# A change to a kernel

A Trainium2 kernel in raw Bass. Each change is traced through the code before it is run; then its result is given, and at the end why.

## The inputs

From the reference program:

~~~python
kernel_name = 'mk_gnn_resnorm_d4_gnn_r8_5e785b'
~~~

The reference program's inputs, by name, type and shape:

~~~text
x: float32 [1024, 512]
src: int32 [32768]
dst: int32 [32768]
L0_gnn_weight: float32 [512, 512]
L0_gnn_bias: float32 [512]
L1_gnn_W1: float32 [512, 512]
L1_gnn_b1: float32 [512]
L1_gnn_W2: float32 [512, 512]
L1_gnn_b2: float32 [512]
L1_gnn_W3: float32 [512, 512]
L1_gnn_b3: float32 [512]
L2_gnn_Wq: float32 [512, 512]
L2_gnn_bq: float32 [512]
L2_gnn_Wk: float32 [512, 512]
L2_gnn_bk: float32 [512]
L2_gnn_Wv: float32 [512, 512]
L2_gnn_bv: float32 [512]
L3_gnn_W1: float32 [512, 512]
L3_gnn_b1: float32 [512]
L3_gnn_W2: float32 [512, 512]
L3_gnn_b2: float32 [512]
~~~

## The kernel

This version passes the check below. Parts that the changes do not touch are left out, as marked.

~~~python
from contextlib import ExitStack
import concourse.bass as bass
from concourse import mybir
ALU = mybir.AluOpType
ACT = mybir.ActivationFunctionType
AX = mybir.AxisListType
F32 = mybir.dt.float32
F32R = mybir.dt.float32r
BF16 = mybir.dt.bfloat16
I32 = mybir.dt.int32
I16 = mybir.dt.int16
U16 = mybir.dt.uint16
P = 128
# ... lines 14 to 27 left out
HALF = 4
ZEROED = 5
def gnn_kernel(nc, x, src, dst, w0, b0, w1, b1, w2, b2, w3, b3, wq, bq, wk, bk, wv, bv, v1, c1, v2, c2, out):
    N, D = x.shape
    E = src.shape[0]
    NB = N // P
    FB = D // P
# ... lines 35 to 42 left out
    with ExitStack() as ctx:
# ... lines 44 to 49 left out
        def at(name, start, shape, dt):
            return nc.alloc_sbuf_tensor_at(name, shape, dt, offset=start)
# ... lines 52 to 56 left out
        def sem(name):
            return ctx.enter_context(nc.semaphore(name))
        W = D * FB * 4
        at_adj = region(NB * N * 4)
        adj = at("adj", at_adj, [P, NB, N], F32R)
# ... lines 62 to 67 left out
        wfold = at("wfold", r0, [P, FB, D], F32)
        mfold = at("mfold", r0 + W, [P, FB, D], F32)
# ... lines 70 to 75 left out
        rest_l1 = at("rest_l1", r1, [P, NB, N], F32R)
        v1_sb = at("v1_sb", r1, [P, FB, D], F32)
        v2_sb = at("v2_sb", r1 + W, [P, FB, D], F32)
        xt = at("xt", r1 + 2 * W, [P, FB, N], F32)
        y3_hi = at("y3_hi", r1 + 2 * W, [P, NB, D], F32R)
        r2 = region(4 * W)
# ... lines 82 to 85 left out
        w2_sb = at("w2_sb", r2, [P, FB, D], F32)
        w3_sb = at("w3_sb", r2 + W, [P, FB, D], F32)
        w1t = at("w1t", r2 + 2 * W, [P, FB, D], F32)
        w12t = at("w12t", r2 + 3 * W, [P, FB, D], F32)
# ... lines 90 to 102 stand in the diff
        r3 = region(4 * W)
        xw = at("xw", r3, [P, NB, D], F32)
        edge_rows = at("edge_rows", r3 + 2 * W, [G, 2, GE], I32)
        bits = at("bits", r3 + 2 * W + 4096, [G, 2, GE], I32)
# ... lines 107 to 111 left out
        link = at("link", r3 + 2 * W, [P, NB, N], BF16)
        deg_row = at("deg_row", r3 + 2 * W, [1, N], F32)
        fours = at("fours", r3 + 2 * W + N * 4, [P, HALF, N], U16)
# ... lines 115 to 126 stand in the diff
        edge_key = at("edge_key", at_keys, [P, 2, CPG * G], F32)
        bqk_rows = at("bqk_rows", at_keys, [P, 2, D], F32)
# ... lines 129 to 136 left out
        at_folds = region(3 * D * 4)
        fold1 = at("fold1", at_folds, [P, D], F32)
        fold2 = at("fold2", at_folds + D * 4, [P, D], F32)
# ... lines 140 to 145 stand in the diff
        dinv_kept = nc.dram_tensor("dinv_kept", [1, N], F32, kind="Internal").ap()
        ident = sb("ident", [P, P], F32)
# ... lines 148 to 168 left out
        dinv = sb("dinv", [P, 2, NB], F32)
# ... lines 170 to 178 left out
        bank = ctx.enter_context(nc.psum_tensor("bank", [P, 8, 512], F32))
# ... lines 180 to 182 left out
        w_in = {k: sem("w_in_" + k) for k in ("q", "k", "2", "3", "1", "v", "v1", "v2")}
# ... lines 184 to 200 left out
        wqk_in, bqk_in = sem("wqk_in"), sem("bqk_in")
        dots_set = sem("dots_set")
        u_kept, u_in = sem("u_kept"), sem("u_in")
        unit_done = sem("unit_done")
        unit_out = sem("unit_out")
# ... lines 206 to 220 left out
        deg_set, dinv_set = sem("deg_set"), sem("dinv_set")
        hi_set, lo_set = sem("hi_set"), sem("lo_set")
        hs_done = sem("hs_done")
        act_out, dve_out = sem("act_out"), sem("dve_out")
# ... lines 225 to 227 left out
        masks_set = sem("masks_set")
        m_summed, wv_summed, xt_summed, tt_summed = sem("m_summed"), sem("wv_summed"), sem("xt_summed"), sem("tt_summed")
# ... lines 230 to 235 stand in the diff
        probs_set = sem("probs_set")
        probs_turned = sem("probs_turned")
# ... lines 238 to 248 left out
        UNITS = x_t[:4] + sum((along[n] for n in range(5)), []) + [("bT", 0, 0)] + along[5]
        UNITS += each("m") + along[6] + along[7]
        UNITS += [("bw", 0, 0)] + each("w12") + [("g", 0, 0)] + each("wf")
        NU = len(UNITS)
# ... lines 253 to 286 left out
        def unit_bank(n):
            if n == NU - 1:
                return bank[:, HALF + 3, :]
            return bank[:, n % 4 + (HALF if n <= UA else 0), :]
# ... lines 291 to 297 stand in the diff
            return (act_out if who == "A" else dve_out), n
# ... lines 299 to 311 stand in the diff
        taken_at, taken = {}, {"A": 0, "D": 0}
        for part in PARTS:
            who = "A" if part[2] == "M1" else "D"
            taken[who] += 2 if part[2] == "M5" else 1
# ... lines 316 to 337 stand in the diff
            return w.rearrange("(c p) n -> p c n", p=P)
        @block.sync
        def _(sp):
# ... lines 341 to 348 left out
            sp.dma_start(wq_sb[:], wview(wq)).then_inc(w_in["q"], 16)
            sp.dma_start(wk_sb[:], wview(wk)).then_inc(w_in["k"], 16)
            for n, b in enumerate((b1, b2)):
                sp.dma_start(brow[n * FB:(n + 1) * FB, :], b.rearrange("(c p) -> c p", p=P)).then_inc(cols_in, 16)
            for t, b in ((bias0, b0), (bias3, b3), (biasv, bv), (biasc1, c1)):
                sp.dma_start(t[:], b.partition_broadcast(P)).then_inc(rows_in, 16)
            sp.dma_start(w1_sb[:], wview(w1)).then_inc(w_in["1"], 16)
            sp.wait_ge(unit_done, upto["wqT"])
# ... lines 357 to 363 stand in the diff
            for n, t in enumerate((fold1, fold2)):
                sp.dma_start(t[:], fold_rows[n, :].partition_broadcast(P)).then_inc(fold_in, 16)
            sp.wait_ge(row_out, 1)
            sp.dma_start(degrees_kept[:], deg_row[0:1, :]).then_inc(deg_kept, 16)
            sp.wait_ge(deg_kept, 16)
            sp.dma_start(degs[:, 1, :], degrees_kept[0, :].rearrange("(j p) -> p j", p=P),
# ... lines 370 to 387 stand in the diff
            sp.dma_start(v2_sb[:], wview(v2)).then_inc(w_in["v2"], 16)
            sp.dma_start(biasc2[:], c2.partition_broadcast(P)).then_inc(rows_in, 16)
# ... lines 390 to 392 left out
            for n, cols in enumerate((low_cols, high_cols)):
                sp.wait_ge(normed, 4 * NB + n)
                sp.dma_start(out[N - P:N, cols], xs[:, NB - 1, cols]).then_inc(stored, 16)
            sp.wait_ge(stored, 16 * (NB + 1))
        @block.gpsimd
        def _(pool):
            chain = [0]
            def then(ins):
                chain[0] += 1
                ins.then_inc(pool_set, 1)
                pool.wait_ge(pool_set, chain[0])
# ... lines 404 to 442 left out
            nc.gpsimd.tensor_tensor(dinv[:, 1, :], degs[:, 1, :], mhalf[:], ALU.pow).then_inc(dinv_set, 1)
            inverse_roots(HALF, NB)
            for j in range(NB):
                pool.wait_ge(lo_set, NB + j + 1)
# ... lines 447 to 459 stand in the diff
            def masks(m):
                if m >= 2:
                    pool.wait_ge(peak_set, m - 1)
                then(nc.gpsimd.tensor_scalar(mask[:, m % 2, :], count[:, TILES[m], 0:N], 1.0, None, ALU.min))
                nc.gpsimd.tensor_scalar(away[:, m % 2, :], mask[:, m % 2, :], -1.0, -NEG,
                                        ALU.add, ALU.mult).then_inc(masks_set, 1)
# ... lines 466 to 472 stand in the diff
                pool.wait_ge(rr_set, j + 1)
                nc.gpsimd.tensor_tensor(xs[:, j, :], xs[:, j, :], biasv[:], ALU.add).then_inc(mix_biased, 1)
# ... lines 475 to 481 left out
            for m in range(NB):
                j = TILES[m]
# ... lines 484 to 490 stand in the diff
            def piece(m):
                n, k = ORDER[m]
                kind, f, h = UNITS[n]
                to = unit_bank(n)
                if k == 0 and n >= 4:
                    pe.wait_ge(unit_out, n - 3 if n < NU - 1 else UA + 1)
# ... lines 497 to 499 left out
                cols = slice(k * P, (k + 1) * P)
                rows = slice(f * P, (f + 1) * P)
# ... lines 502 to 593 left out
            def turn_links(h):
# ... lines 595 to 598 left out
                to = bank[:, HALF + h % 3, :].bitcast(BF16)
# ... lines 600 to 605 left out
                piece(m)
            for h in range(NB):
# ... lines 608 to 631 stand in the diff
                for n in ks:
                    k = order[n]
                    pe.wait_ge(lo_set, lo_from + n + 1)
                    for f in range(FB):
                        if n == 0:
                            bank_free(s, f)
                        to = bank[:, HALF * (s % 2) + f, :]
# ... lines 639 to 645 left out
            def cols_steps(s, mat, y, lo_from, more=None, order=range(NB)):
                for ks in (range(HALF), range(HALF, NB)):
                    for half in range(2):
                        cols_part(s + half, ks, mat, y, lo_from, more, order)
            def part_taken(part):
                who, n = taken_at[part]
                pe.wait_ge(act_parts if who == "A" else dve_parts, n)
            def bank_free(s, b):
                if s == 0:
                    if b == 0:
                        pe.wait_ge(counted, 1)
# ... lines 657 to 674 stand in the diff
                    pe.wait_ge(*freed(s - 2, b))
            def by_cols(g):
                return lambda k, j: g[:, k, j * P:(j + 1) * P]
            def weight_step(s, half, g, w, g_from):
# ... lines 679 to 690 stand in the diff
            def degree_row(first):
                pe.wait_ge(cols_set, 1)
                for half in range(2):
# ... lines 694 to 696 left out
            def turn_step(s, half, norms):
                for f in range(FB):
                    bank_free(s, f)
                    for b in range(HALF):
                        j = HALF * half + b
                        pe.wait_ge(normed, norms + j + 1)
                        mm = pe.transpose(bank[:, HALF * (s % 2) + f, b * P:(b + 1) * P],
                                          xs[:, j, f * P:(f + 1) * P], ident[:])
                    mm.then_inc(hs_done, 1)
# ... lines 706 to 721 left out
            rows_step(1, sym, ya, 0, before={NB - 1: load_big})
            big = big_at_pe[0]
# ... lines 724 to 772 stand in the diff
                    pe.wait_ge(xt_summed, right_at[m])
                if of == "s" and m == "M1":
                    pe.wait_ge(dve_parts, taken_at["t", 1, "M2"][1])
                elif of == "s" and m == "M2":
# ... lines 777 to 783 stand in the diff
                            mm = pe.matmul(to[:, i * D // 2:(i + 1) * D // 2], b[:, k, rows], a[:, k, :],
                                           start=k == 0, stop=k == 1)
                else:
# ... lines 787 to 792 stand in the diff
                    for part in PARTS[BEFORE_SCORES:BEFORE_SCORES + HALF]:
                        part_taken(part)
# ... lines 795 to 800 left out
            def mix(m):
# ... lines 802 to 804 left out
                for j in range(NB):
# ... lines 806 to 816 stand in the diff
                for m in ("M1", "M2", "M6"):
                    part("s", n, m)
# ... lines 819 to 828 left out
            for m in range(4, NB):
                mix(m)
                if m < 6:
# ... lines 832 to 844 stand in the diff
                pe.wait_ge(rest_set, 2)
                layer3([adj, rest_l3])
        @block.scalar
        def _(act):
            def copy_unit(n):
                kind, f, h = UNITS[n]
                at_bank = unit_bank(n)
# ... lines 852 to 865 left out
                else:
                    to = {"wqT": wqt, "wkT": wkt, "xw": xw, "w1T": w1t, "w12": w12t,
# ... lines 868 to 875 left out
            def far_one_hots(slot, n, before):
                act.wait_ge(apart_set, before + 1)
                nc.scalar.activation(lo_far[:, slot], apart[:, n], ACT.Relu,
                                     scale=-1.0, bias=ones[:, 0:1]).then_inc(act_hot_set, 1)
# ... lines 880 to 940 left out
            def copy_cols(s, half, to, bias=None):
                for f in range(FB):
                    act.wait_ge(hs_done, s * HALF + f + 1)
                    at_bank = bank[:, HALF * (s % 2) + f, :]
                    to_f = to[:, f, half * D:(half + 1) * D]
                    if bias is None:
                        nc.scalar.copy(to_f, at_bank).then_inc(act_out, 1)
                    else:
                        nc.scalar.activation(to_f, at_bank, ACT.Identity, bias=bias[:, f:f + 1]).then_inc(act_out, 1)
            def high(y, k, of):
                nc.scalar.activation(y[0][:, k, :], of, ACT.Copy, scale=dinv[:, 1, k:k + 1]).then_inc(hi_set, 1)
            act.wait_ge(dinv_set, 1)
# ... lines 953 to 972 stand in the diff
                nc.scalar.activation(score[:, m % 4, :], score[:, m % 4, :], ACT.Exp, bias=peak[:, 1, t:t + 1],
                                     accum_out=esum[:, 0, t:t + 1]).then_inc(probs_set, 1)
            def copy_probs(m):
# ... lines 976 to 978 left out
                nc.scalar.copy(probt[:, m % 2, :, :].rearrange("p j q -> p (j q)"),
                               bank[:, HALF:HALF + 2, :].rearrange("p a b -> p (a b)")).then_inc(probt_set, 1)
# ... lines 981 to 990 stand in the diff
            first_part("s", 1)
# ... lines 992 to 1013 left out
            first_part("h", 1)
            for m in range(NB):
                k = PAIRS[m]
# ... lines 1017 to 1024 stand in the diff
            chain = [0]
            def then(ins):
                chain[0] += 1
                ins.then_inc(dve_set, 1)
                dve.wait_ge(dve_set, chain[0])
# ... lines 1030 to 1095 left out
            with dve.Fori(0, rounds) as r:
# ... lines 1097 to 1112 left out
                for n in range(G - BODY, G):
                    if n % HALF == 0:
                        places = places_at(n)
# ... lines 1116 to 1123 stand in the diff
            for h in range(NB):
                V.tensor_scalar(link[:, h, :], count[:, h, 0:N], 1.0, None, ALU.min).then_inc(link_set, 1)
# ... lines 1126 to 1158 left out
            def residual(n, s, of_bias, scale):
                added(n, s, of_bias, scale)
                dve.wait_ge(*freed(s, n % HALF))
                moments(n)
            def normalise(n):
                j = tile_of(n)
                dve.wait_ge(rstd_set, n + 1)
                V.tensor_scalar(xs[:, j, :], xs[:, j, :], mv[:, j, 0:1], rstd[:, j:j + 1],
                                ALU.subtract, ALU.mult).then_inc(normed, 1)
            def make_rest(rest, turn):
                for h in range(NB):
# ... lines 1170 to 1173 left out
                    ins = V.tensor_tensor(rest[:, h, own], rest[:, h, own].bitcast(F32), ident[:], ALU.add)
# ... lines 1175 to 1182 left out
            big = dve.value_load(flags[0:1, 4:5], min_val=0, max_val=1)
# ... lines 1184 to 1205 left out
            dve.wait_ge(wqk_in, 32)
            dve.wait_ge(bqk_in, 32)
            for n, (w, to) in enumerate(((wk_rows, tb), (wq_rows, ucol))):
                for k in range(FB):
                    V.tensor_tensor_reduce(out=w[:, k, :], in0=w[:, k, :], in1=bqk_rows[:, n, :], scale=SCALE, scalar=0.0,
                                           op0=ALU.mult, op1=ALU.add, accum_out=to[:, k:k + 1]).then_inc(dots_set, 1)
            dve.wait_ge(dots_set, 2 * FB)
            V.tensor_tensor_reduce(out=wq_rows[:, 0, :], in0=bqk_rows[:, 0, :], in1=bqk_rows[:, 1, :], scale=SCALE,
# ... lines 1214 to 1235 stand in the diff
                to, own = block_of(of, n, to), block_of(of, n, own)
                if f is not None and of == "t":
                    ins = V.scalar_tensor_tensor(out=to, in0=at_bank, scalar=tb[:, f + n:f + n + 1], in1=own,
                                                 op0=ALU.add, op1=ALU.add)
                else:
                    ins = V.tensor_tensor(to, at_bank, own, ALU.add)
                ins.then_inc(dve_parts, 1)
            def own_done(of, n, m, more=0):
                dve.wait_ge(dve_parts, taken_at[of, n, m][1] + more)
            def m2(of, n):
                who, count_ = taken_at[of, n, "M1"]
                dve.wait_ge(act_parts, count_)
                add_part(of, n, "M2", "C11", "C12", 0)
            def m6(of, n):
                add_part(of, n, "M6", "C12", "C12")
            def m7(of, n):
# ... lines 1252 to 1255 left out
            def m5(of, n):
                own_done(of, n, "M7")
                add_part(of, n, "M5", "C22", "C21")
                add_part(of, n, "M5", "C12", "C12")
            def m3(of, n):
                own_done(of, n, "M5")
# ... lines 1262 to 1267 stand in the diff
                    then(V.tensor_tensor_reduce(out=fold2[:], in0=xs[:, j, :], in1=urow[:], scale=1.0, scalar=0.0,
                                                op0=ALU.mult, op1=ALU.add, accum_out=rr[:, j:j + 1]))
                    V.tensor_scalar(rr[:, j:j + 1], rr[:, j:j + 1], c0[:], None, ALU.add).then_inc(rr_set, 1)
# ... lines 1271 to 1284 stand in the diff
                step("t", 0)
                step("t", 1)
                if step is not m6:
# ... lines 1288 to 1297 left out
            def mask_scores(m):
# ... lines 1299 to 1303 left out
                then(V.tensor_tensor_reduce(out=row, in0=row, in1=away[:, m % 2, :],
                                            scale=1.0, scalar=-3.0e38, op0=ALU.add, op1=ALU.max,
# ... lines 1306 to 1365 left out
            def hidden_at(m):
                k = PAIRS[m]
                own_done("h", k % HALF // 2, "M4" if k < HALF else "M3")
                V.tensor_tensor(hidden[:, m % 4, :], wide[:, k, :], biasc1[:], ALU.add).then_inc(hidden_set, 1)
            def hidden_low(m):
                k = PAIRS[m]
                dve.wait_ge(hi_set, 5 * NB + m + 1)
                then(V.tensor_scalar(hidden[:, m % 4, :], hidden[:, m % 4, :], dinv[:, 1, k:k + 1], 0.0,
# ... lines 1374 to 1394 stand in the diff
                m6("h", n)
                m7("h", n)
                m5("h", n)
# ... lines 1398 to 1404 left out
                hidden_at(4 * n + 3)
# ... lines 1406 to 1422 stand in the diff
            V.tensor_scalar(veps[:, j:j + 1], mv[:, j, 1:2], EPS, None, ALU.add).then_inc(var_set, 1)
            dve.wait_ge(rstd_set, 4 * NB)
            for cols in (low_cols, high_cols):
                V.tensor_scalar(xs[:, j, cols], xs[:, j, cols], mv[:, j, 0:1], rstd[:, j:j + 1],
                                ALU.subtract, ALU.mult).then_inc(normed, 1)
# ... lines 1428 to 1444 left out
~~~

## The check

Each version is built for the chip and then run in the instruction-level simulator with its race detector on. The run must end, and the outputs must be finite and agree with the reference within bounds. A version can fail by a data race, a semaphore race, a deadlock, NaN or inf, wrong values, a read of memory that it has not written, or a refusal by the build. The simulator fills memory that was never written with NaN and refuses most reads of bytes that still belong to an earlier tile.

## Change 1, to the kernel above

~~~diff
--- before.py
+++ after.py
@@ -90,13 +90,12 @@
         ya = (at("ya_hi", r2, [P, NB, D], F32R), at("ya_lo", r2 + 2 * W, [P, NB, D], F32R))
         rows_a = at("rows_a", r2 + 2 * W, [P, NB, D], F32)
         wk_rows = at("wk_rows", r2 + 2 * W, [P, FB, D], F32)
-        wq_rows = at("wq_rows", r2 + 3 * W, [P, FB, D], F32)
-        gt1 = at("gt1", r2, [P, NB, FB, P], F32)
+        gt1 = at("gt1", r2, [P, FB, N], F32)
+        dinv_row1 = at("dinv_row1", r2 + 3 * W, [P, N], F32)
         gt3 = at("gt3", r2, [P, FB, N], F32)
         score = at("score", r2, [P, 4, N], F32)
         away = at("away", r2 + 4 * N * 4, [P, 2, N], F32)
         mask = at("mask", r2 + 6 * N * 4, [P, 2, N], BF16)
-        wv_sums = at("wv_sums", r2 + 2 * N * 4, [P, 3, 2, D // 2], F32)
         m_sums = at("m_sums", r0, [P, 3, 2, D // 2], F32)
         tt_sums = at("tt_sums", r0, [P, 3, 2, D], F32)
         xt_sums = at("xt_sums", r1, [P, 3, 2, D], F32)
@@ -115,12 +114,17 @@
         twos = at("twos", r3 + 2 * W + N * 12, [P, 2, N], U16)
         col_sums = at("col_sums", r3 + 2 * W + N * 4, [P, N], F32)
         yb = (at("yb_hi", r3, [P, NB, D], F32R), at("yb_lo", r3 + 2 * W, [P, NB, D], F32R))
-        rows_b = at("rows_b", r3 + 2 * W, [P, NB, D], F32)
+        gt1_sums = at("gt1_sums", r3, [P, 3, 2, D], F32)
+        rows_b = at("rows_b", r3, [P, NB, D], F32)
+        ya1 = (at("ya1_hi", r3 + 2 * W, [P, NB, D], F32R), at("ya1_lo", r2 + 2 * W, [P, NB, D], F32R))
+        yb1 = (at("yb1_hi", r2, [P, NB, D], F32R), at("yb1_lo", r3, [P, NB, D], F32R))
         vv = at("vv", r3, [P, NB, D], F32)
         tt = at("tt", r3 + 2 * W, [P, FB, N], F32)
         rest_l3 = at("rest_l3", r3, [P, NB, N], F32R)
         r4 = region(W)
         wv_sb = at("wv_sb", r4, [P, FB, D], F32)
+        wq_rows = at("wq_rows", r4, [P, FB, D], F32)
+        f_sums = at("f_sums", r4, [P, 3, 2, D // 2], F32)
         hidden = at("hidden", r4, [P, 4, D], F32)
         probt = at("probt", r4, [P, 2, NB, P], F32)
         at_keys = region(2 * CPG * G * 4 + D * 4)
@@ -140,6 +144,8 @@
         grow = fold2[0:2, :]
         urow = at("urow", at_folds + 2 * D * 4, [P, D], F32)
         v1_sums = at("v1_sums", at_folds, [P, 3, 2, D // 2], F32)
+        wv_sums = (at("wv_sums1", at_folds, [P, 2, D // 2], F32)[:],) + tuple(
+            at("wv_sums" + str(n), r2 + 7 * N * 4 + n * D * 4, [P, 2, D // 2], F32)[:] for n in range(2))
         wide = at("wide", r1 + 2 * W, [P, NB, D], F32)
         gt_sums = at("gt_sums", r2 + 2 * W, [P, 3, 2, D], F32)
         dinv_row = at("dinv_row", r2 + 2 * W + 3 * 2 * D * 4, [P, N], F32)
@@ -230,6 +236,7 @@
         part_done = sem("part_done")
         v1_summed, gt_summed, hidden_set = sem("v1_summed"), sem("gt_summed"), sem("hidden_set")
         dinv_out, dinv_in = sem("dinv_out"), sem("dinv_in")
+        f_summed, gt1_summed, folded = sem("f_summed"), sem("gt1_summed"), sem("folded")
         act_parts, dve_parts = sem("act_parts"), sem("dve_parts")
         rr_set, mix_biased = sem("rr_set"), sem("mix_biased")
         peak_set = sem("peak_set")
@@ -291,7 +298,7 @@
         EAGER = NB - 4
         low_cols, high_cols = slice(0, D // 2), slice(D // 2, D)
         y3 = (y3_hi, y3_lo)
-        WHO = "DD" "AA" "DD" "DD" "DD" "AA" "DD" "AA" "DD"
+        WHO = "DD" "DD" "DD" "DD" "AA" "DD" "AA" "DD"
         def freed(s, b):
             who = WHO[s]
             n = HALF * WHO[:s].count(who) + b + 1
@@ -299,13 +306,16 @@
         TILES = [h * HALF + i for i in range(HALF) for h in range(2)]
         def tile_of(n):
             return TILES[n % NB] if n // NB == 2 else n % NB
-        PARTS = [(of, n, m) for of in "tv" for m in ("M1", "M2") for n in range(2)]
+        PAIRS = [4, 5, 0, 1, 6, 7, 2, 3]
+        PARTS = [("f", n, m) for n in range(2) for m in ("M1", "M2")]
+        PARTS += [("f", n, m) for n in range(2) for m in ("M6", "M7", "M5", "M3", "M4")]
+        FOLDED = len(PARTS)
+        PARTS += [(of, n, m) for of in "tv" for m in ("M1", "M2") for n in range(2)]
         PARTS += [(of, n, m) for of in "tv" for m in ("M6", "M7", "M5", "M3", "M4") for n in range(2)]
         BEFORE_SCORES = len(PARTS)
         PARTS += [("s", n, m) for m in ("M1", "M2", "M6", "M7", "M5", "M3", "M4") for n in range(2)]
         PARTS += [("s", n, m) for n in (2, 3) for m in ("M1", "M2", "M6", "M7", "M5", "M3", "M4")]
         IN_LAYER2 = len(PARTS)
-        PAIRS = [4, 5, 0, 1, 6, 7, 2, 3]
         PARTS += [("h", n, m) for n in range(2) for m in ("M1", "M2")]
         PARTS += [("h", n, m) for n in range(2) for m in ("M6", "M7", "M5", "M3", "M4")]
         part_at = {part: n + 1 for n, part in enumerate(PARTS)}
@@ -316,22 +326,24 @@
             taken_at[part] = who, taken[who]
         def bank_of(part):
             n = part_at[part] - 1
-            if part[0] == "h":
-                return (n - IN_LAYER2) % 8
-            return n % 8 if n < BEFORE_SCORES + HALF else n % 4
+            if part[0] in "fh":
+                return (n - (IN_LAYER2 if part[0] == "h" else 0)) % 8
+            return (n - FOLDED) % (8 if n < BEFORE_SCORES + HALF else 4)
         def as_rows(of, at_bank):
-            return at_bank.rearrange("p (i c) -> p i c", i=2) if of in "vh" else at_bank
+            return at_bank.rearrange("p (i c) -> p i c", i=2) if of in "fvh" else at_bank
         def block_of(of, n, name):
             h, w = int(name[2]) - 1, int(name[1]) - 1
             if of == "t":
                 return tt[:, 2 * w + n, h * D:(h + 1) * D]
-            if of in "vh":
-                to = vv if of == "v" else wide
+            if of in "fvh":
+                to = {"f": rows_a, "v": vv, "h": wide}[of]
                 return to[:, HALF * h + 2 * n:HALF * h + 2 * n + 2, w * D // 2:(w + 1) * D // 2]
             return score[:, 2 * (n % 2) + w, h * D:(h + 1) * D]
+        def three(sums):
+            return [sums[:, n] for n in range(3)]
         def left_of(w, sums, h):
             return {"A11": w[:, 0:2, 0:h], "A12": w[:, 2:4, 0:h], "A22": w[:, 2:4, h:2 * h], "S3": w[:, 0:2, h:2 * h],
-                    "S1": sums[:, 0], "S2": sums[:, 1], "S4": sums[:, 2]}
+                    "S1": sums[0], "S2": sums[1], "S4": sums[2]}
         LEFT = {"M1": "A11", "M2": "A12", "M3": "S4", "M4": "A22", "M5": "S1", "M6": "S2", "M7": "S3"}
         block = ctx.enter_context(nc.Block())
         def wview(w):
@@ -357,7 +369,7 @@
             sp.dma_start(w2_sb[:], wview(w2)).then_inc(w_in["2"], 16)
             sp.wait_ge(unit_done, upto["wkT"])
             sp.dma_start(w3_sb[:], wview(w3)).then_inc(w_in["3"], 16)
-            sp.dma_start(wv_sb[:], wview(wv)).then_inc(w_in["v"], 16)
+            sp.dma_start(wq_rows[:], wview(wq)).then_inc(wqk_in, 16)
             sp.wait_ge(unit_out, upto["g"])
             sp.dma_start(fold_rows[:, :], grow).then_inc(fold_kept, 16)
             sp.wait_ge(fold_kept, 16)
@@ -370,18 +382,20 @@
                          allow_slow_non_contiguous=True).then_inc(deg_in, 16)
             for n, b in enumerate((bq, bk)):
                 sp.dma_start(bqk_rows[:, n, :], b.partition_broadcast(P)).then_inc(bqk_in, 16)
+            sp.wait_ge(dinv_set, 1)
+            sp.dma_start(dinv_kept[0, :].rearrange("(j p) -> p j", p=P), dinv[:, 1, :],
+                         allow_slow_non_contiguous=True).then_inc(dinv_out, 16)
+            sp.wait_ge(dinv_out, 16)
             sp.wait_ge(hs_done, 2 * HALF)
             sp.dma_start(wk_rows[:], wview(wk)).then_inc(wqk_in, 16)
-            sp.dma_start(wq_rows[:], wview(wq)).then_inc(wqk_in, 16)
+            sp.dma_start(dinv_row1[:], dinv_kept[0, :].partition_broadcast(P)).then_inc(dinv_in, 16)
             sp.wait_ge(dots_set, 2 * FB + 1)
             sp.dma_start(u_rows[0, :].rearrange("(c p) -> p c", p=P), ucol[:],
                          allow_slow_non_contiguous=True).then_inc(u_kept, 16)
             sp.wait_ge(u_kept, 16)
             sp.dma_start(urow[:], u_rows[0, :].partition_broadcast(P)).then_inc(u_in, 16)
-            sp.wait_ge(dinv_set, 1)
-            sp.dma_start(dinv_kept[0, :].rearrange("(j p) -> p j", p=P), dinv[:, 1, :],
-                         allow_slow_non_contiguous=True).then_inc(dinv_out, 16)
-            sp.wait_ge(dinv_out, 16)
+            sp.wait_ge(part_done, FOLDED)
+            sp.dma_start(wv_sb[:], wview(wv)).then_inc(w_in["v"], 16)
             sp.wait_ge(part_done, IN_LAYER2)
             sp.dma_start(dinv_row[:], dinv_kept[0, :].partition_broadcast(P)).then_inc(dinv_in, 16)
             sp.dma_start(v1_sb[:], wview(v1)).then_inc(w_in["v1"], 16)
@@ -447,13 +461,17 @@
                 nc.gpsimd.tensor_tensor(xs[:, j, :], xs[:, j, :], bias3[:], ALU.add).then_inc(biased, 1)
             def left_sums(w, sums, done):
                 h = D // 2
-                then(nc.gpsimd.tensor_tensor(sums[:, 0], w[:, 0:2, h:D], w[:, 2:4, h:D], ALU.add))
-                then(nc.gpsimd.tensor_tensor(sums[:, 1], sums[:, 0], w[:, 0:2, 0:h], ALU.subtract))
+                then(nc.gpsimd.tensor_tensor(sums[0], w[:, 0:2, h:D], w[:, 2:4, h:D], ALU.add))
+                then(nc.gpsimd.tensor_tensor(sums[1], sums[0], w[:, 0:2, 0:h], ALU.subtract))
                 nc.gpsimd.tensor_tensor(w[:, 0:2, h:D], w[:, 0:2, 0:h], w[:, 0:2, h:D], ALU.subtract)
-                nc.gpsimd.tensor_tensor(sums[:, 2], w[:, 2:4, 0:h], sums[:, 1], ALU.subtract).then_inc(done, 1)
+                nc.gpsimd.tensor_tensor(sums[2], w[:, 2:4, 0:h], sums[1], ALU.subtract).then_inc(done, 1)
+            pool.wait_ge(unit_out, NU)
+            pool.wait_ge(dots_set, 2 * FB + 1)
+            left_sums(wfold, three(f_sums), f_summed)
+            pool.wait_ge(part_done, FOLDED)
+            left_sums(mfold, three(m_sums), m_summed)
             pool.wait_ge(hs_done, HALF * 6)
-            left_sums(mfold, m_sums, m_summed)
-            pool.wait_ge(hs_done, HALF * 8)
+            pool.wait_ge(*freed(5, HALF - 1))
             pool.wait_ge(w_in["v"], 16)
             left_sums(wv_sb, wv_sums, wv_summed)
             inverse_roots(NB, 2 * NB)
@@ -466,7 +484,7 @@
             pool.wait_ge(xt_summed, 4)
             masks(0)
             masks(1)
-            pool.wait_ge(hs_done, HALF * 12)
+            pool.wait_ge(hs_done, HALF * 10)
             pool.wait_ge(rows_in, 16 * 4)
             for m in range(NB):
                 j = TILES[m]
@@ -484,7 +502,7 @@
                 pool.wait_ge(lo_set, 4 * NB + m + 1)
                 nc.gpsimd.tensor_tensor(xs[:, j, :], xs[:, j, :], biasc2[:], ALU.add).then_inc(biased, 1)
             pool.wait_ge(w_in["v1"], 16)
-            left_sums(v1_sb, v1_sums, v1_summed)
+            left_sums(v1_sb, three(v1_sums), v1_summed)
             inverse_roots(3 * NB, 4 * NB)
         @block.tensor
         def _(pe):
@@ -608,24 +626,25 @@
                 turn_links(h)
                 for m in REST[h:h + 1]:
                     piece(m)
-            def rows_step(s, mat, y, lo_from, more=None, before={}):
-                for k in range(NB):
-                    if k in before:
-                        before[k]()
-                    pe.wait_ge(lo_set, lo_from + k + 1)
+            def rows_step(s, mat, y, lo_from, more=None, before={}, order=range(NB)):
+                for n in range(NB):
+                    k = order[n]
+                    if n in before:
+                        before[n]()
+                    pe.wait_ge(lo_set, lo_from + n + 1)
                     if s < 2:
                         pe.wait_ge(sym_set, k + 1)
                     for b in range(HALF):
                         j = HALF * (s % 2) + b
-                        if k == 0:
+                        if n == 0:
                             bank_free(s, b)
                         to = bank[:, HALF * (s % 2) + b, :]
                         for m in [mat] + ([more] if more is not None else []):
                             for part in range(2):
                                 mm = pe.matmul(to, m[:, k, j * P:(j + 1) * P], y[part][:, k, :],
-                                               start=k == 0 and part == 0 and m is mat,
-                                               stop=k == NB - 1 and part == 1 and (more is None or m is more))
-                        if k == NB - 1:
+                                               start=n == 0 and part == 0 and m is mat,
+                                               stop=n == NB - 1 and part == 1 and (more is None or m is more))
+                        if n == NB - 1:
                             mm.then_inc(hs_done, 1)
             def cols_part(s, ks, mat, y, lo_from, more, order):
                 half = slice((s % 2) * D, (s % 2 + 1) * D)
@@ -657,18 +676,18 @@
                 elif s == 1:
                     if b == 2:
                         pe.wait_ge(row_out, 1)
-                elif s == 12:
+                elif s == 4 or s == 12:
+                    part_taken(PARTS[(0 if s == 4 else IN_LAYER2) + 8 + b])
+                elif s == 5 or s == 13:
+                    part_taken(PARTS[(0 if s == 5 else IN_LAYER2) + (12 + b if b < 2 else 4 + b)])
+                elif s == 10:
                     if b == 0:
                         for part in PARTS[IN_LAYER2 - HALF:IN_LAYER2]:
                             part_taken(part)
-                elif s == 13:
+                elif s == 11:
                     if b == 0:
                         pe.wait_ge(probt_set, NB)
                         pe.wait_ge(mixed_out, NB)
-                elif s == 14:
-                    part_taken(PARTS[IN_LAYER2 + 8 + b])
-                elif s == 15:
-                    part_taken(PARTS[IN_LAYER2 + (12 + b if b < 2 else 4 + b)])
                 else:
                     if s == 2 and b == 0:
                         pe.wait_ge(row_out, 1)
@@ -679,12 +698,12 @@
                 for b in range(HALF):
                     bank_free(s, b)
                     j = HALF * half + b
-                    for cols in (low_cols, high_cols) if (s, b) == (17, HALF - 1) else (slice(0, D),):
+                    for cols in (low_cols, high_cols) if (s, b) == (15, HALF - 1) else (slice(0, D),):
                         for k in range(FB):
                             if b == 0:
                                 pe.wait_ge(*freed(g_from, k))
                             if cols is high_cols:
-                                pe.wait_ge(*freed(16, 0))
+                                pe.wait_ge(*freed(14, 0))
                             mm = pe.matmul(bank[:, 0 if cols is high_cols else HALF * (s % 2) + b, cols],
                                            g(k, j), w[:, k, cols], start=k == 0, stop=k == FB - 1)
                         mm.then_inc(hs_done, 1)
@@ -724,49 +743,40 @@
             with pe.If(big > 0):
                 pe.wait_ge(rest_set, 1)
                 pe.nop()
-            def layer1(mats):
-                more = mats[1] if len(mats) > 1 else None
-                cols_steps(2, adj, yb, NB, more)
-                for half in range(2):
-                    weight_step(4 + half, half, lambda k, j: gt1[:, j, k, :], wfold, 2 + half)
-                for s, y, lo_from in ((6, ya, 2 * NB), (8, yb, 3 * NB)):
-                    for half in range(2):
-                        rows_step(s + half, adj, y, lo_from, more)
-            with pe.If(big < 1):
-                layer1([adj])
-            with pe.Else():
-                layer1([adj, rest_l1])
             def right_of(w, sums):
                 return {"M1": w[:, 0:2, 0:D], "M2": w[:, 2:4, 0:D], "M3": w[:, 2:4, D:N], "M7": w[:, 0:2, D:N],
                         "M5": sums[:, 0], "M6": sums[:, 1], "M4": sums[:, 2]}
-            right, right_h = right_of(xt, xt_sums), right_of(gt3, gt_sums)
+            rights = {"f": right_of(gt1, gt1_sums), "h": right_of(gt3, gt_sums)}
+            for of in "tvs":
+                rights[of] = right_of(xt, xt_sums)
             right_at = {"M5": 1, "M6": 2, "M7": 3, "M4": 4}
-            lefts = {"t": left_of(mfold, m_sums, D // 2), "v": left_of(wv_sb, wv_sums, D // 2),
-                     "s": left_of(tt, tt_sums, D), "h": left_of(v1_sb, v1_sums, D // 2)}
+            lefts = {"f": left_of(wfold, three(f_sums), D // 2), "h": left_of(v1_sb, three(v1_sums), D // 2),
+                     "t": left_of(mfold, three(m_sums), D // 2), "v": left_of(wv_sb, wv_sums, D // 2),
+                     "s": left_of(tt, three(tt_sums), D)}
             def part(of, n, m):
                 at = part_at[of, n, m] - 1
                 to = bank[:, bank_of((of, n, m)), :]
-                a, b = lefts[of][LEFT[m]], (right_h if of == "h" else right)[m]
+                a, b = lefts[of][LEFT[m]], rights[of][m]
                 if of == "t" and m == "M1" and n == 0:
                     pe.wait_ge(m_summed, 1)
                 if of == "v" and m == "M1" and n == 0:
                     pe.wait_ge(wv_summed, 1)
-                if of == "h":
-                    p = at - IN_LAYER2
-                    if p == 0:
-                        pe.wait_ge(v1_summed, 1)
+                if of in "fh":
+                    p, s = (at, 2) if of == "f" else (at - IN_LAYER2, 10)
+                    if p == HALF:
+                        pe.wait_ge(f_summed if of == "f" else v1_summed, 1)
                     if p < HALF:
-                        pe.wait_ge(*freed(12, max(p, 1 if m == "M1" else 3)))
+                        pe.wait_ge(*freed(s, max(p, 1 if m == "M1" else 3)))
                     elif p < 2 * HALF:
-                        pe.wait_ge(*freed(13, p - HALF))
+                        pe.wait_ge(*freed(s + 1, p - HALF))
                     else:
                         part_taken(PARTS[at - 8])
                     if m in right_at:
-                        pe.wait_ge(gt_summed, right_at[m])
-                elif at < HALF:
-                    pe.wait_ge(*freed(10, max(at, 1 if m == "M1" else 3)))
-                elif at < 2 * HALF:
-                    pe.wait_ge(*freed(11, at - HALF))
+                        pe.wait_ge(gt1_summed if of == "f" else gt_summed, right_at[m])
+                elif at < FOLDED + HALF:
+                    pe.wait_ge(*freed(8, max(at - FOLDED, 1 if m == "M1" else 3)))
+                elif at < FOLDED + 2 * HALF:
+                    pe.wait_ge(*freed(9, at - FOLDED - HALF))
                 else:
                     part_taken(PARTS[at - (8 if at < BEFORE_SCORES + 8 else HALF)])
                 if of in "tv" and m in right_at:
@@ -777,7 +787,7 @@
                     pe.wait_ge(dve_parts, taken_at["t", 1, "M4"][1])
                 elif of == "s":
                     pe.wait_ge(tt_summed, 1)
-                if of in "vh":
+                if of in "fvh":
                     for i in range(2):
                         rows = slice((2 * n + i) * P, (2 * n + i + 1) * P)
                         for k in range(2):
@@ -787,6 +797,19 @@
                     for k in range(2):
                         mm = pe.matmul(to, a[:, k, n * P:(n + 1) * P], b[:, k, :], start=k == 0, stop=k == 1)
                 mm.then_inc(part_done, 1)
+            def layer1(mats):
+                more = mats[1] if len(mats) > 1 else None
+                cols_steps(2, adj, yb, NB, more)
+                for n in range(FOLDED):
+                    part(*PARTS[n])
+                for half in range(2):
+                    rows_step(4 + half, adj, ya1, 2 * NB, more, order=PAIRS)
+                for half in range(2):
+                    rows_step(6 + half, adj, yb1, 3 * NB, more)
+            with pe.If(big < 1):
+                layer1([adj])
+            with pe.Else():
+                layer1([adj, rest_l1])
             def turn_probs(m):
                 pe.wait_ge(probs_set, m + 1)
                 if m == 0:
@@ -806,11 +829,11 @@
                     mm = pe.matmul(bank[:, 6 + m % 2, :], probt[:, m % 2, j, :], vv[:, j, :],
                                    start=j == 0, stop=j == NB - 1)
                 mm.then_inc(mixed, 1)
-            turn_step(10, 0, NB)
-            for n in range(4):
+            turn_step(8, 0, NB)
+            for n in range(FOLDED, FOLDED + HALF):
                 part(*PARTS[n])
-            turn_step(11, 1, NB)
-            for n in range(4, part_at["s", 1, "M4"]):
+            turn_step(9, 1, NB)
+            for n in range(FOLDED + HALF, part_at["s", 1, "M4"]):
                 part(*PARTS[n])
             turn_probs(0)
             for n in (2, 3):
@@ -832,13 +855,13 @@
                     turn_probs(m + 2)
             def layer3(mats):
                 more = mats[1] if len(mats) > 1 else None
-                cols_steps(12, adj, y3, 4 * NB, more, TILES)
+                cols_steps(10, adj, y3, 4 * NB, more, TILES)
                 for n in range(IN_LAYER2, len(PARTS)):
                     part(*PARTS[n])
-                cols_steps(14, adj, y3, 5 * NB, more, PAIRS)
+                cols_steps(12, adj, y3, 5 * NB, more, PAIRS)
                 pe.wait_ge(w_in["v2"], 16)
                 for half in range(2):
-                    weight_step(16 + half, half, by_cols(gt3), v2_sb, 14 + half)
+                    weight_step(14 + half, half, by_cols(gt3), v2_sb, 12 + half)
             with pe.If(big < 1):
                 layer3([adj])
             with pe.Else():
@@ -953,20 +976,20 @@
             for k in range(NB):
                 act.wait_ge(normed, k + 1)
                 high(yb, k, xs[:, k, :])
-            for half in range(2):
-                for f in range(FB):
-                    act.wait_ge(hs_done, (2 + half) * HALF + f + 1)
-                    nc.scalar.copy(gt1[:, half * HALF:(half + 1) * HALF, f, :],
-                                   bank[:, HALF * half + f, :].rearrange("p (b c) -> p b c", c=P)).then_inc(act_out, 1)
-            for s, y, rows in ((4, ya, rows_a), (6, yb, rows_b)):
-                for k in range(NB):
-                    act.wait_ge(*freed(s + k // HALF, k % HALF))
-                    high(y, k, rows[:, k, :])
             def first_part(of, n):
                 act.wait_ge(part_done, part_at[of, n, "M1"])
                 if of == "s" and n >= 2:
                     act.wait_ge(probs_turned, 2 * n - 3)
                 nc.scalar.copy(block_of(of, n, "C12"), as_rows(of, bank[:, bank_of((of, n, "M1")), :])).then_inc(act_parts, 1)
+            act.wait_ge(*freed(3, HALF - 1))
+            first_part("f", 0)
+            first_part("f", 1)
+            for m in range(NB):
+                act.wait_ge(folded, m + 1)
+                high(ya1, PAIRS[m], rows_a[:, PAIRS[m], :])
+            for k in range(NB):
+                act.wait_ge(*freed(4 + k // HALF, k % HALF))
+                high(yb1, k, rows_b[:, k, :])
             def exponents(m):
                 act.wait_ge(peak_set, m + 1)
                 t = TILES[m]
@@ -981,10 +1004,10 @@
             def high3(m):
                 act.wait_ge(normed, 2 * NB + m + 1)
                 high(y3, TILES[m], xs[:, TILES[m], :])
-            copy_cols(10, 0, xt)
+            copy_cols(8, 0, xt)
             first_part("t", 0)
             first_part("t", 1)
-            copy_cols(11, 1, xt)
+            copy_cols(9, 1, xt)
             first_part("v", 0)
             first_part("v", 1)
             first_part("s", 0)
@@ -1017,8 +1040,8 @@
                 act.wait_ge(hidden_set, m + 1)
                 nc.scalar.activation(y3[0][:, k, :], hidden[:, m % 4, :], ACT.Relu,
                                      scale=dinv[:, 1, k:k + 1]).then_inc(hi_set, 1)
-            copy_cols(14, 0, gt3)
-            copy_cols(15, 1, gt3)
+            copy_cols(12, 0, gt3)
+            copy_cols(13, 1, gt3)
         @block.vector
         def _(dve):
             V = nc.vector
@@ -1116,8 +1139,8 @@
                     one_group(n, places[n % HALF], r * G + n, n % SLOTS, n + AHEAD if n + AHEAD < G else None)
             dve.wait_ge(win_added, rounds * G + 2)
             V.memset(rr[:], 0.0).then_inc(counted, 1)
-            def low(n, y, of, scale):
-                k = n % NB
+            def low(n, y, of, scale, k=None):
+                k = n % NB if k is None else k
                 dve.wait_ge(hi_set, n + 1)
                 V.scalar_tensor_tensor(out=y[1][:, k, :], in0=of, scalar=scale, in1=y[0][:, k, :].bitcast(F32),
                                        op0=ALU.mult, op1=ALU.subtract).then_inc(lo_set, 1)
@@ -1214,22 +1237,6 @@
                                    scalar=0.0, op0=ALU.mult, op1=ALU.add, accum_out=c0[:]).then_inc(dots_set, 1)
             dve.wait_ge(dots_set, 2 * FB + 1)
             dve.wait_ge(fold_in, 32)
-            for n, y, rows, fold in ((0, ya, rows_a, fold2), (1, yb, rows_b, fold1)):
-                for k in range(NB + 1):
-                    if k < NB:
-                        dve.wait_ge(hs_done, (4 + 2 * n) * HALF + k + 1)
-                        V.scalar_tensor_tensor(out=rows[:, k, :], in0=bank[:, k, :],
-                                               scalar=dinv[:, 1, k:k + 1], in1=fold[:],
-                                               op0=ALU.mult, op1=ALU.add).then_inc(dve_out, 1)
-                    if k >= 1:
-                        low((2 + n) * NB + k - 1, y, rows[:, k - 1, :], dinv[:, 1, k - 1:k])
-            for j in range(NB):
-                if j == HALF:
-                    normalise(NB + HALF - 1)
-                residual(NB + j, 8 + j // HALF, NB + j + 1, 1)
-                if j % HALF:
-                    normalise(NB + j - 1)
-            normalise(2 * NB - 1)
             def add_part(of, n, m, to, own, f=None):
                 dve.wait_ge(part_done, part_at[of, n, m])
                 at_bank = as_rows(of, bank[:, bank_of((of, n, m)), :])
@@ -1262,6 +1269,59 @@
                 add_part(of, n, "M3", "C12", "C12", 0)
             def m4(of, n):
                 add_part(of, n, "M4", "C21", "C21")
+            def scaled_cols(s, to, by):
+                for half in range(2):
+                    cols = slice(half * D, (half + 1) * D)
+                    for f in range(FB):
+                        dve.wait_ge(hs_done, (s + half) * HALF + f + 1)
+                        V.tensor_tensor(to[:, f, cols], bank[:, HALF * half + f, :], by[:, cols], ALU.mult).then_inc(dve_out, 1)
+            def right_sums(w, sums, done, s):
+                dve.wait_ge(*freed(s, 1))
+                V.tensor_tensor(sums[:, 0], w[:, 0:2, D:N], w[:, 0:2, 0:D], ALU.subtract).then_inc(done, 1)
+                dve.wait_ge(*freed(s, 3))
+                dve.wait_ge(done, 1)
+                V.tensor_tensor(sums[:, 1], w[:, 2:4, D:N], sums[:, 0], ALU.subtract).then_inc(done, 1)
+                V.tensor_tensor(w[:, 0:2, D:N], w[:, 2:4, D:N], w[:, 0:2, D:N], ALU.subtract).then_inc(done, 1)
+                dve.wait_ge(done, 2)
+                V.tensor_tensor(sums[:, 2], w[:, 2:4, 0:D], sums[:, 1], ALU.subtract).then_inc(done, 1)
+            dve.wait_ge(dinv_in, 16)
+            scaled_cols(2, gt1, dinv_row1)
+            right_sums(gt1, gt1_sums, gt1_summed, 3)
+            m2("f", 0)
+            m2("f", 1)
+            def fold_at(m):
+                k = PAIRS[m]
+                own_done("f", k % HALF // 2, "M4" if k < HALF else "M3")
+                V.tensor_tensor(rows_a[:, k, :], rows_a[:, k, :], fold2[:], ALU.add).then_inc(folded, 1)
+            def fold_low(m):
+                dve.wait_ge(folded, m + 1)
+                low(2 * NB + m, ya1, rows_a[:, PAIRS[m], :], dinv[:, 1, PAIRS[m]:PAIRS[m] + 1], PAIRS[m])
+            for n in range(2):
+                for step in (m6, m7, m5, m3):
+                    step("f", n)
+                fold_at(4 * n)
+                fold_at(4 * n + 1)
+                fold_low(4 * n)
+                m4("f", n)
+                fold_at(4 * n + 2)
+                fold_low(4 * n + 1)
+                fold_at(4 * n + 3)
+                fold_low(4 * n + 2)
+                fold_low(4 * n + 3)
+            for k in range(NB + 1):
+                if k < NB:
+                    dve.wait_ge(hs_done, 4 * HALF + k + 1)
+                    V.scalar_tensor_tensor(out=rows_b[:, k, :], in0=bank[:, k, :], scalar=dinv[:, 1, k:k + 1], in1=fold1[:],
+                                           op0=ALU.mult, op1=ALU.add).then_inc(dve_out, 1)
+                if k >= 1:
+                    low(3 * NB + k - 1, yb1, rows_b[:, k - 1, :], dinv[:, 1, k - 1:k])
+            for j in range(NB):
+                if j == HALF:
+                    normalise(NB + HALF - 1)
+                residual(NB + j, 6 + j // HALF, NB + j + 1, 1)
+                if j % HALF:
+                    normalise(NB + j - 1)
+            normalise(2 * NB - 1)
             def row_terms(first, last):
                 for j in range(first, last):
                     dve.wait_ge(normed, NB + j + 1)
@@ -1271,14 +1331,7 @@
             dve.wait_ge(u_in, 16)
             m2("t", 0)
             m2("t", 1)
-            dve.wait_ge(*freed(11, 1))
-            V.tensor_tensor(xt_sums[:, 0], xt[:, 0:2, D:N], xt[:, 0:2, 0:D], ALU.subtract).then_inc(xt_summed, 1)
-            dve.wait_ge(*freed(11, 3))
-            dve.wait_ge(xt_summed, 1)
-            V.tensor_tensor(xt_sums[:, 1], xt[:, 2:4, D:N], xt_sums[:, 0], ALU.subtract).then_inc(xt_summed, 1)
-            V.tensor_tensor(xt[:, 0:2, D:N], xt[:, 2:4, D:N], xt[:, 0:2, D:N], ALU.subtract).then_inc(xt_summed, 1)
-            dve.wait_ge(xt_summed, 2)
-            V.tensor_tensor(xt_sums[:, 2], xt[:, 2:4, 0:D], xt_sums[:, 1], ALU.subtract).then_inc(xt_summed, 1)
+            right_sums(xt, xt_sums, xt_summed, 9)
             m2("v", 0)
             m2("v", 1)
             for step in (m6, m7, m5, m3, m4):
@@ -1374,21 +1427,9 @@
                                      ALU.mult, ALU.max))
                 V.tensor_tensor(y3[1][:, k, :], hidden[:, m % 4, :], y3[0][:, k, :].bitcast(F32),
                                 ALU.subtract).then_inc(lo_set, 1)
-            dve.wait_ge(dinv_in, 16)
-            for s in (12, 13):
-                half = slice((s % 2) * D, (s % 2 + 1) * D)
-                for f in range(FB):
-                    dve.wait_ge(hs_done, s * HALF + f + 1)
-                    V.tensor_tensor(gt3[:, f, half], bank[:, HALF * (s % 2) + f, :], dinv_row[:, half],
-                                    ALU.mult).then_inc(dve_out, 1)
-            dve.wait_ge(*freed(13, 1))
-            V.tensor_tensor(gt_sums[:, 0], gt3[:, 0:2, D:N], gt3[:, 0:2, 0:D], ALU.subtract).then_inc(gt_summed, 1)
-            dve.wait_ge(*freed(13, 3))
-            dve.wait_ge(gt_summed, 1)
-            V.tensor_tensor(gt_sums[:, 1], gt3[:, 2:4, D:N], gt_sums[:, 0], ALU.subtract).then_inc(gt_summed, 1)
-            V.tensor_tensor(gt3[:, 0:2, D:N], gt3[:, 2:4, D:N], gt3[:, 0:2, D:N], ALU.subtract).then_inc(gt_summed, 1)
-            dve.wait_ge(gt_summed, 2)
-            V.tensor_tensor(gt_sums[:, 2], gt3[:, 2:4, 0:D], gt_sums[:, 1], ALU.subtract).then_inc(gt_summed, 1)
+            dve.wait_ge(dinv_in, 32)
+            scaled_cols(10, gt3, dinv_row)
+            right_sums(gt3, gt_sums, gt_summed, 11)
             m2("h", 0)
             m2("h", 1)
             for n in range(2):
@@ -1406,17 +1447,17 @@
                 hidden_low(4 * n + 2)
                 hidden_low(4 * n + 3)
             for j in range(NB - 1):
-                residual(3 * NB + j, 16 + j // HALF, 3 * NB, 1)
+                residual(3 * NB + j, 14 + j // HALF, 3 * NB, 1)
                 if j >= 1:
                     normalise(3 * NB + j - 1)
             normalise(4 * NB - 2)
             j = NB - 1
             dve.wait_ge(biased, 3 * NB)
             for n, cols in enumerate((low_cols, high_cols)):
-                dve.wait_ge(hs_done, 18 * HALF + n)
+                dve.wait_ge(hs_done, 16 * HALF + n)
                 V.scalar_tensor_tensor(out=xs[:, j, cols], in0=bank[:, (NB - 1, 0)[n], cols], scalar=dinv[:, 1, j:j + 1],
                                        in1=xs[:, j, cols], op0=ALU.mult, op1=ALU.add).then_inc(dve_out, 1)
-                dve.wait_ge(dve_out, freed(17, HALF - 1)[1] + n)
+                dve.wait_ge(dve_out, freed(15, HALF - 1)[1] + n)
                 ins = V.bn_stats(stats2[:, n, :], xs[:, j, cols])
             then(ins)
             then(V.bn_aggr(mv[:, j, :], stats2[:].rearrange("p n s -> p (n s)")))
~~~

### Trace

1. The diff, hunk by hunk.
 - Layout: gt1 becomes [P,FB,N]; dinv_row1 is at r2+3W; wq_rows and f_sums go to r4; gt1_sums, rows_b, ya1 and yb1 lie over r2/r3; wv_sums splits into three tiles.
 - Semaphores f_summed, gt1_summed, folded are added.
 - WHO loses one "DD", and its first "AA" turns into D.
 - PARTS gains 14 "f" parts (FOLDED=14); bank_of, block_of and left_of follow.
 - SP: wq_rows loads early, dinv is stored early, dinv_row1 is loaded, and wv waits for FOLDED.
 - Pool: left_sums takes lists, f_sums is added, waits are renumbered.
 - PE: rows_step gets `order`; bank_free is renumbered; `part` serves "f" and "h" in one branch; layer1 uses seven products.
 - ACT: the gt1 copies go, first_part("f") and `folded` arrive.
 - DVE: scaled_cols, right_sums, fold_at, fold_low; dinv_in waits for 16, then 32.

2. Sizes. N=1024, D=512, NB=8, FB=4, W=8192. gt1 takes r2..r2+16384. rows_a and ya1_lo share r2+16384..32768. dinv_row1 takes r2+24576..28672, which is rows_a tiles 4 and 5. No `region` call grows, so no space sum is needed.

3. Can rows_a overwrite dinv_row1 while it is read? ACT writes C12 (tiles 4..7, low columns) only after `act.wait_ge(*freed(3, HALF - 1))`. WHO[:3] holds three D, so that is dve_out>=16, the last scaled_cols(2) write. The DVE writes of rows_a need part_done and follow it too. Its DMA waits for hs_done>=8, when ya has been read. Closed.

4. wq_rows and f_sums at r4. f_sums is 6144 bytes. Pool waits `dots_set, 2 * FB + 1`, after the last wq_rows read. wv_sb overwrites r4 after `part_done, FOLDED`, when all 14 products are complete. m_sums lies over wfold at r0 and has the same wait. Both orders hold.

5. wv_sums. The first tile is fold1's 2048 bytes; Pool waits freed(5,3) = dve_out>=24, which is the eighth and last rows_b read of fold1. The others fill r2+28672..32768, over ya1_lo tiles 6 and 7; hs_done>=24 means steps 4 and 5 have read them. mask ends at r2+28672. No overlap remains.

6. Banks of the f parts. p=0..3 use banks 0..3 and wait freed(2, ·); p=4..7 use 4..7 after freed(3,p-4); p=8..13 wait for PARTS[at-8], banks 0..5. Step 4 then waits for PARTS 8..11 (banks 0..3). Step 5 waits for 12, 13, 6, 7 (banks 4..7). Steps 6 and 7 wait for freed(4,b), freed(5,b). Each bank is drained before reuse.

7. The f order of tiles. PAIRS[0]=4 waits for M3 of n=0, PAIRS[2]=0 for M4, PAIRS[4]=6 for M3 of n=1. fold_at(4n) and (4n+1) come after m3, (4n+2) after m4. ACT writes ya1_hi in PAIRS order and hi_set runs 17..24; fold_low waits for 2NB+m+1; PE waits for lo_set 17+n with `k = order[n]`. These agree. yb1_hi over gt1 and rows_b over gt1_sums are written only after step-4 products, which PE completes after the f products.

8. Does M1 of "f" have wfold? ACT wrote wfold in its unit copies, before its hi_set increments for yb; those lead through lo_set to PE's waits. M1 and M2 read `w[:,0:2,0:h]` and `w[:,2:4,0:h]`, which left_sums leaves alone. Moving the f_summed wait to p=4 is sound for "f", since M6 is the first user of the sums.

9. Does the same move hold for "h"? The old branch had `if p == 0: pe.wait_ge(v1_summed, 1)`. The new one has `if p == HALF:` for both kinds. v1_sb is not computed early. SP does `sp.wait_ge(part_done, IN_LAYER2)`, issues dinv_row, then `sp.dma_start(v1_sb[:], wview(v1)).then_inc(w_in["v1"], 16)`. The printed waiter on that semaphore is Pool: `pool.wait_ge(w_in["v1"], 16)` before left_sums, whose end sets v1_summed.

10. Running the h parts. p=0 is ("h",0,"M1"), with lhsT from v1_sb[:,0:2,0:256]. Its waits: `freed(10, 1)`, a dve_out count; m is not in right_at, so nothing more. p=1 reads v1_sb[:,2:4,0:256] after freed(10,3); p=2 and p=3 likewise. Only p=4, M6, waits for v1_summed.

11. Could another edge cover p=0? scaled_cols(10) runs after `dve.wait_ge(dinv_in, 32)`. dinv_in counts only the two dinv row loads; the second is issued before v1's DMA and says nothing about v1's completion. The Trainium skill's page "DMA: Bandwidth & Descriptors" says that only the full completion count shows landed data, and that one issuing queue does not give completion order.

12. Could cols_steps(10) inherit it from Pool? It waits for lo_set 4NB+n+1, from DVE behind ACT's hi_set. Pool waits on those same lo_set counts to add biasc2, and only then waits for w_in["v1"]. Its later `biased` users are at the end of layer 3. PE's bank_free(10) and (11) wait for parts, probt_set and mixed_out, all from layer 2. The printed layer3 waits only for w_in["v2"], and that after the h parts. Some lines in the mix area are left out; no printed line there orders v1.

13. So the DMA's write of v1_sb and PE's reads at p=0..3 have no edge between them. Even when cols_steps(10) lasts long enough for the data to land, the accesses are unordered. If the data were late, PE would read the earlier xt_sums bytes at r1.

14. Remaining places. dinv_in 16 then 32: the second DMA follows part_done IN_LAYER2, which needs DVE past its first wait, so the counts do not mix. wqk_in is waited in full at 32. `dinv_set, 1` on SP follows deg_in's issue, and no cycle appears. The final waits, hs_done 16*HALF+n and freed(15,3)+n, match sixteen steps.

15. Weighing. The layer 1 rewrite closes at each place tried. The shared p==HALF wait takes away the only printed order between v1's load and the first four "h" products. That is a race on every schedule for a detector that follows semaphore edges; stale values would be only possible. The forecast is a data race on v1_sb.

Verdict before the run: it fails with a data race (chance of passing: 8 in 100).

### Result

The version failed with a data race.

~~~text
RaceCondition: Single-core race (core 0)
READ(v1_sb_63) without proper synchronization with prior op WRITE(v1_sb_63) that updates w_in_v1 to 16, but this READ only waited on w_in_v1 >= 0. The prior op is SDMA packets on HWDGE queue of SP (qSPDynamicHW) engines 0,1,2,3,4,5,6,7,8,9,10,11,12,13,14,15 (#34 on engine 0).
Prior Instruction I-215 :  SP DMACopy out=[dt.float32@v1_sb_63_set:[[2048, 128], [512, 4], [1, 512]]] in=[dt.float32@in_L3_gnn_W1_dram_set:[[512, 128], [65536, 4], [1, 512]]] queue=qSPDynamicHW mode=Copy oob_is_err=True cce_op=AluOpType.bypass single_packet=False ant_dge_precooked=True  update:S[w_in_v1]+=16
Current Instruction I-4128 :  PE Matmult wait:S[dve_out]>=34 out=[dt.float32@bank_set:[[4096, 128], [1, 256]]] in=[dt.float32@v1_sb_63_set:[[2048, 128], [1, 256]], dt.float32@gt3_81_set:[[4096, 128], [1, 128]]] start_tensor_calc=True stop_tensor_calc=False tile_size=(128, 128) tile_position=(0, 0) 
~~~

## Trying a fix

Step 9 found it; steps 10 to 13 follow it. I-4128, waiting for dve_out>=34 (freed(10, 1)), reads v1_sb without a wait for I-215's w_in_v1 to reach 16. A repair needs that wait before the first "h" product; placed in `part`, it leaves v1_summed at M6.

~~~diff
--- before.py
+++ after.py
@@ -764,4 +764,6 @@
                 if of in "fh":
                     p, s = (at, 2) if of == "f" else (at - IN_LAYER2, 10)
+                    if of == "h" and p == 0:
+                        pe.wait_ge(w_in["v1"], 16)
                     if p == HALF:
                         pe.wait_ge(f_summed if of == "f" else v1_summed, 1)
~~~

The full count of 16 puts the load before all "h" products on PE. M1 and M2 read columns 0:256, while Pool writes only v1_sb[:, 0:2, 256:512], as with wfold in the "f" parts. The load waits for part_done IN_LAYER2, reached before these products, so no cycle arises. The remaining risk is a fault in layer 3 that this race hid, in renumbered counts or reused space; the printed counts agree, so a pass is likely. Chance of passing: 88 in 100.

The patched version passed the check.

The run confirms that the wait on `w_in["v1"]` removes the reported race and that nothing it hid fails the check; the patched version was not run on a chip. The patch cures the fault: PE must hold the first "h" product until the load completes, while the sums can still overlap M1 and M2. Moving the `v1_summed` wait for "h" back to p == 0 would also mend it, but would give up that overlap.

## Why change 1 failed

The rule: an engine's read of a DMA's destination must be ordered after the DMA's data has landed; the full count on its completion semaphore, directly or through a chain of waits, gives that order. It comes from the Trainium skill's page "DMA: Bandwidth & Descriptors".

Before the change the chain was indirect. The wait on `v1_summed` at p == 0 stood behind Pool's own wait for the load, so it ordered the load as well as the sums.

On a chip PE could read stale bytes if the load is late. The long column steps may hide it; that timing is not run.

The trace in hindsight. The forecast was right by the right cause, and steps 9 to 11 decided it. Two details of step 10 are false. First, `v1_sb` is not the lhsT. In `pe.matmul(to[:, i * D // 2:(i + 1) * D // 2], b[:, k, rows], a[:, k, :],` the lhsT is `gt3` and `v1_sb` is the moving operand. Second, p=2 is not like p=1: it is ("h", 1, "M1"), which reads `v1_sb[:, 0:2, 0:256]` after `freed(10, 2)`. The missing order is the same either way. Step 12 left the mix area open because lines there are left out; the message shows that no order was hidden there. Step 8 leaned on unprinted unit copies for `wfold`; the patched version keeps that code and passes. The trace named no second fault.

To carry over. When a wait is moved later because the value it names is first used later, list what else it ordered, such as the DMA load its producer had waited for, and check each earlier reader of that buffer.
